# A change to a kernel

A Trainium2 kernel in raw Bass for eight cores. Each change is traced through the code before it is run; then its result is given, and at the end why.

## The inputs

From the reference program:

~~~python
kernel_name = 'mk_seq_preln_d1_jaxref_r8_187753'
_drawn_inputs = setup_inputs
def setup_inputs(seed: int=0):
    np.random.seed(seed)
    _w = jnp.asarray
    def _L0_attn_setup():
        import jax, jax.numpy as jnp
        import numpy as np
        N, L, D_IN, H, HD, D_OUT = (4, 256, 128, 16, 64, 128)
        DIM = H * HD
        key = jax.random.key(seed)
        ks = jax.random.split(key, 5)
        s_in = 1.0 / np.sqrt(D_IN)
        s_d = 1.0 / np.sqrt(DIM)
        return {'data': jax.random.normal(ks[0], (N, L, D_IN), jnp.float32), 'W_qkv': jax.random.uniform(ks[1], (D_IN, 3 * DIM), jnp.float32, -s_in, s_in), 'b_qkv': jax.random.uniform(ks[2], (3 * DIM,), jnp.float32, -s_in, s_in), 'W_out': jax.random.uniform(ks[3], (DIM, D_OUT), jnp.float32, -s_d, s_d), 'b_out': jax.random.uniform(ks[4], (D_OUT,), jnp.float32, -s_d, s_d)}
    _L0_attn_in = _L0_attn_setup()
    def _L0_ffn_setup():
        import jax, jax.numpy as jnp
        import numpy as np
        E = 8
        H = 128
        M = 256
        K = 2
        SE = 1
        BSZ, SEQ = (2, 128)
        W_SCALE = 0.02
        key = jax.random.key(seed)
        ks = jax.random.split(key, 9)
        return {'x': jax.random.normal(ks[0], (BSZ, SEQ, H), jnp.float32), 'gate_w': jax.random.normal(ks[1], (E, H), jnp.float32) * W_SCALE, 'beta': jnp.zeros((E,), jnp.float32), 'gate_proj_w': jax.random.normal(ks[2], (E, H, M), jnp.float32) * W_SCALE, 'up_proj_w': jax.random.normal(ks[3], (E, H, M), jnp.float32) * W_SCALE, 'down_proj_w': jax.random.normal(ks[4], (E, M, H), jnp.float32) * W_SCALE, 'shared_gate_w': jax.random.normal(ks[5], (SE, H, M), jnp.float32) * W_SCALE, 'shared_up_w': jax.random.normal(ks[6], (SE, H, M), jnp.float32) * W_SCALE, 'shared_down_w': jax.random.normal(ks[7], (SE, M, H), jnp.float32) * W_SCALE}
    _L0_ffn_in = _L0_ffn_setup()
    _d = {'L0_attn_data': _L0_attn_in['data'], 'L0_attn_W_qkv': _L0_attn_in['W_qkv'], 'L0_attn_b_qkv': _L0_attn_in['b_qkv'], 'L0_attn_W_out': _L0_attn_in['W_out'], 'L0_attn_b_out': _L0_attn_in['b_out'], 'L0_ffn_gate_w': _L0_ffn_in['gate_w'], 'L0_ffn_beta': _L0_ffn_in['beta'], 'L0_ffn_gate_proj_w': _L0_ffn_in['gate_proj_w'], 'L0_ffn_up_proj_w': _L0_ffn_in['up_proj_w'], 'L0_ffn_down_proj_w': _L0_ffn_in['down_proj_w'], 'L0_ffn_shared_gate_w': _L0_ffn_in['shared_gate_w'], 'L0_ffn_shared_up_w': _L0_ffn_in['shared_up_w'], 'L0_ffn_shared_down_w': _L0_ffn_in['shared_down_w']}
    _x0 = _d['L0_attn_data']
    _d['L0_attn_data'] = jax.random.normal(jax.random.fold_in(jax.random.key(seed), 1), (8, 512, 128), dtype=_x0.dtype)
    del _x0
    return _d
def setup_inputs(seed=0):
    import zlib
    import numpy as np
    out = dict(_drawn_inputs(seed))
    spreads = {'L0_ffn_beta': (0.0, 0.8)}
    factors = {'L0_attn_W_qkv': 3.154,
     'L0_attn_b_out': 3.063,
     'L0_ffn_gate_w': 8.0,
     'L0_ffn_gate_proj_w': 8.0,
     'L0_ffn_up_proj_w': 8.0,
     'L0_ffn_down_proj_w': 8.0,
     'L0_ffn_shared_gate_w': 6.906,
     'L0_ffn_shared_up_w': 6.82,
     'L0_ffn_shared_down_w': 6.831}
    for name, (base, spread) in spreads.items():
        noise = np.random.default_rng([zlib.crc32(name.encode()), seed]).standard_normal(out[name].shape)
        drawn = base * np.exp(spread * noise) if base else spread * noise
        out[name] = jnp.asarray(drawn.astype(out[name].dtype))
    for name, factor in factors.items():
        out[name] = (out[name] * factor).astype(out[name].dtype)
    return out
~~~

## The kernel

This version passes the check below. Parts that the changes do not touch are left out, as marked.

~~~python
from contextlib import ExitStack
import numpy as np
import concourse.bacc as bacc
import concourse.mybir as mybir
from concourse.bass_utils import run_bass_kernel_spmd
F32, F32R, F16, U32 = mybir.dt.float32, mybir.dt.float32r, mybir.dt.float16, mybir.dt.uint32
ALU, ACT, AX = mybir.AluOpType, mybir.ActivationFunctionType, mybir.AxisListType
NCORES = 8
P = 128
L = 512
D = 128
HD = 64
NPAIR = 8
DIM = 2 * HD * NPAIR
KT = L // P
NE, M = 8, 256
MT = M // P
NEXP = NE + 1
WE = 2 * M + MT * D
# ... lines 20 to 24 left out
def build_program():
# ... lines 26 to 29 left out
    xt_in = given("xt", (D, L))
    wqk_in = given("wqk", (D, NPAIR, 2, P))
    wv_in = given("wv", (D, DIM))
    wo_in = given("wo", (P, NPAIR, D))
    bias_in = given("bias", (P, 3 * NPAIR + 1))
    gate_in = given("gate", (P, 2 * NE))
    exp_in = given("experts", (NEXP, P, WE))
    out_t = nc.dram_tensor("out_t", (D, L), F32, kind="ExternalOutput").ap()
    ctx = ExitStack()
    with ctx:
# ... lines 40 to 45 left out
        def bank(name, cols=512):
            return ctx.enter_context(nc.psum_tensor(name, [P, cols], F32))
        def wait(eng, s, n):
            if n > 0:
                eng.wait_ge(s, n)
        xn = sb("xn", [P, KT, D], F32)
        xT = sb("xT", [P, 2, L], F32R)
        xT_hi, xT_lo = xT[:, 0], xT[:, 1]
        yT = sb("yT", [P, L], F32)
        raw = sb("raw", [P, 2 * DIM + DIM + NPAIR * D], F32)
        raw_qk = raw[:, 0:2 * DIM].rearrange("p (r s d) -> p r s d", r=NPAIR, s=2)
        raw_v = raw[:, 2 * DIM:3 * DIM]
        raw_wo = raw[:, 3 * DIM:].rearrange("p (r d) -> p r d", r=NPAIR)
        raw_exp = [raw[:, i * WE:(i + 1) * WE] for i in range(RAW_SLOTS)]
        wqk = sb("wqk_s", [P, NPAIR, 2, 2, P], F32R)
        wv = sb("wv_s", [P, 2, DIM], F32R)
        wo = sb("wo_s", [P, NPAIR, 2, D], F32R)
        w_exp = sb("w_exp", [P, NEXP, 2, WE], F32R)
        qk = sb("qk", [P, 2, 2, 4, L], F32R)
# ... lines 65 to 70 stand in the diff
        k_first, q_second, k_second = e32[:, 1, 0:L], e32[:, 0, 0:L], e32[:, 0, L:]
        o_sb = sb("o_sb", [P, KT, P], F32)
        m_row = sb("m_row", [2 * KT, P], F32R)
        mx = sb("mx", [P, 2, KT], F32)
        ones_first = w_exp[:, NEXP - 1, 0, 0:P]
        m_first = w_exp[:, NEXP - 1, 0, P:P + L]
        rec = sb("rec", [P, KT], F32)
        ident = sb("ident", [P, P], F32)
        bias = sb("bias_s", [P, 3 * NPAIR + 1], F32)
# ... lines 80 to 90 left out
        both = sb("both", [P, KT, 2, NE], F32)
# ... lines 92 to 98 left out
        hf = prob32[:, 0:4 * L].rearrange("p (b m q) -> p b m q", b=2, m=MT)
        cb = prob32[:, 4 * L:6 * L].rearrange("p (b q) -> p b q", b=2)
        o_out = prob32[:, 6 * L:7 * L]
        cT = nat[:, 0, 0]
        sel = nat[:, 0, 1:3].rearrange("r j (e m) -> r (j e) m", m=P)
        o_chan = raw[:, (RAW_SLOTS - 1) * WE:(RAW_SLOTS - 1) * WE + L]
        qk_pair, ox_pair = bank("qk_bank", 2 * L), bank("ox_bank", 2 * L)
        qv_bank, k_bank = qk_pair[:, 0:L], qk_pair[:, L:]
        o_bank, x_bank = ox_pair[:, 0:L], ox_pair[:, L:]
        s_bank = [bank(f"scores{i}", 2 * L) for i in range(2)]
        quarter = [b[:, s * L:(s + 1) * L] for b in s_bank for s in range(2)]
        H = L // 2
# ... lines 111 to 116 stand in the diff
        s_cst, s_oz, s_sel, s_eps, s_stat, s_mv, s_lv, s_rstd, s_xn = sems("identity o_zeros selectors eps stats mean_var log_var rstd normalised")
        s_tr, s_xh, s_xl, s_x2 = sems("x_transposed x_hi x_lo residual_by_tokens")
        s_whi, s_wsp = sems("w_hi w_split")
        s_v, s_vh, s_vl, s_ones, s_k2 = sems("v_done v_hi v_lo v_ones k2_ones")
        s_q, s_k, s_kf, s_ot, s_y, s_mt = sems("q_done k_done first_copies ot_done y_done mt_done")
        s_mm, s_sm, s_pv, s_exp = sems("max_mm scores_done pv_done exp_done")
        s_qh, s_kh, s_oh, s_mr = sems("q_hi k_hi o_hi mrow")
        s_ql, s_kl, s_ol, s_mx, s_on, s_rec, s_ya, s_pl, s_pd = sems("q_lo k_lo o_lo maxed o_norm o_rec y_acc p_lo p_lo_vector")
# ... lines 125 to 128 left out
        s_eh, s_el, s_ev = sems("expert_hi expert_lo expert_lo_vector")
# ... lines 130 to 139 left out
        def split3(pe, out_ap, sta_hi, sta_lo, mov_hi, mov_lo, start=True, stop=True):
            pe.matmul(out_ap, sta_hi, mov_hi, start=start, stop=False)
            pe.matmul(out_ap, sta_hi, mov_lo, start=False, stop=False)
            return pe.matmul(out_ap, sta_lo, mov_hi, start=False, stop=stop)
        x2_bank = (qv_bank, x_bank)
        xT_bank = (o_bank, quarter[1], quarter[1], o_bank)
        def ln_tiles(g):
            for i in range(HT):
                t = (g % 2) * HT + i
# ... lines 149 to 152 left out
        def ln_aggr(dve, g):
            dve.wait_ge(s_stat, HT * (g + 1))
            for t, _ in ln_tiles(g):
                dve.bn_aggr(mv[:, t, :], stats[:, t, :]).then_inc(s_mv, 1)
        def ln_rstd(act, g):
            ts = slice((g % 2) * HT, (g % 2 + 1) * HT)
            act.wait_ge(s_mv, HT * (g + 1))
            act.activation(logvar[:, ts], mv[:, ts, 1], ACT.Ln, bias=eps[:, 0:1]).then_inc(s_lv, 1)
            act.wait_ge(s_lv, g + 1)
            act.activation(rstd[:, ts], logvar[:, ts], ACT.Exp, scale=-0.5).then_inc(s_rstd, 1)
        def ln_norm(dve, g):
            dve.wait_ge(s_rstd, g + 1)
            for t, src in ln_tiles(g):
                dve.tensor_scalar(xn[:, t, :], src, mv[:, t, 0:1], rstd[:, t:t + 1],
                                  ALU.subtract, ALU.mult).then_inc(s_xn, 1)
        def ln_transpose(pe, g):
            for i, (t, _) in enumerate(ln_tiles(g)):
                pe.wait_ge(s_xn, HT * g + i + 1)
                last = pe.transpose(xT_bank[g][:, i * P:(i + 1) * P], xn[:, t, :], ident[:, :])
            last.then_inc(s_tr, 1)
# ... lines 173 to 175 left out
        def xT_low(dve, g):
            dve.wait_ge(s_xh, g + 1)
            dve.tensor_tensor(xT_lo[:, HALF[g % 2]], xT_bank[g][:, 0:H],
                              xT_hi[:, HALF[g % 2]].bitcast(F32), ALU.subtract).then_inc(s_xl, 1)
        FIRST, SECOND = 2, 4
        w_parts = [(wqk[:, 0, :, 0, :], wqk[:, 0, :, 1, :], raw_qk[:, 0]),
# ... lines 182 to 185 left out
                   (wo[:, :, 0, :], wo[:, :, 1, :], raw_wo)]
        def weight_hi(act, n):
            hi, _, src = w_parts[n]
            act.wait_ge(s_wr[n], 16)
            act.activation(hi, src, ACT.Copy).then_inc(s_whi, 1)
        def weight_lo(eng, n):
            hi, lo, src = w_parts[n]
            eng.wait_ge(s_whi, n + 1)
            eng.tensor_tensor(lo, src, hi.bitcast(F32), ALU.subtract).then_inc(s_wsp, 1)
        def expert_hi(act, n):
            act.wait_ge(s_er[n % RAW_SLOTS], 16 * (n // RAW_SLOTS + 1))
            act.activation(w_exp[:, n, 0], raw_exp[n % RAW_SLOTS], ACT.Copy).then_inc(s_eh, 1)
        def expert_lo(eng, n, part=slice(0, WE)):
            eng.wait_ge(s_eh, n + 1)
            return eng.tensor_tensor(w_exp[:, n, 1, part], raw_exp[n % RAW_SLOTS][:, part],
                                     w_exp[:, n, 0, part].bitcast(F32), ALU.subtract)
        def load_expert(sp, n):
            if n < RAW_SLOTS:
                sp.wait_ge(s_wsp, 4 if n == 0 else len(w_parts))
            else:
                sp.wait_ge(s_el, n - RAW_SLOTS + 1)
            sp.dma_start(raw_exp[n % RAW_SLOTS], exp_in[n]).then_inc(s_er[n % RAW_SLOTS], 16)
        VCHUNKS, VH, VT = 8, 4, 2
        def v_chunk(i):
            heads, tiles = (i // 2) * VH, (i % 2) * VT
            return slice(heads, heads + VH), slice(tiles, tiles + VT)
        def v_bank(i):
            return (qv_bank, k_bank, x_bank, x_bank)[i] if i < 4 else qv_bank
        def v_bank4(i):
            return v_bank(i)[:, :].rearrange("p (t h d) -> p t h d", t=VT, d=HD)
        def v_at(i, part):
            hs, ts = v_chunk(i)
            return v_hl[:, ts, hs, (slice(0, HD), slice(HD + 1, VD))[part]]
        def max_pair(u, j):
            if u == 0:
                return s_bank[j % 2]
            return (ox_pair, qk_pair)[j % 2]
        def mt_at(u, h=0):
            if u == 0:
                return (o_bank[0:1, :], x_bank[0:HD + 1, :])[h]
            return k_bank[0:2 * KT, 0:P]
# ... lines 227 to 234 left out
        tail_o_bank = (o_bank, k_bank, o_bank, quarter[2])
        tail_ot_bank = (quarter[0], k_bank)
# ... lines 237 to 239 left out
        def qk_bank(u, s):
            return (o_bank, x_bank)[s] if u == 1 else (qv_bank, k_bank)[s]
        def pe_qk(pe, u):
            pe.wait_ge(s_wsp, u + 1 if u < FIRST else 4 if u < SECOND else 5)
            for s in range(2):
                w = wqk[:, u, s]
                if s == 1 and u > 1:
                    pe.wait_ge(s_mr, u + 1)
                split3(pe, qk_bank(u, s), w[:, 0], w[:, 1], xT_hi, xT_lo).then_inc((s_q, s_k)[s], 1)
        def pe_v(pe, i):
            hs, ts = v_chunk(i)
            cols = slice(hs.start * HD, hs.stop * HD)
            for j in range(VT):
                t = slice((ts.start + j) * P, (ts.start + j + 1) * P)
                last = split3(pe, v_bank(i)[:, j * VH * HD:(j + 1) * VH * HD], xT_hi[:, t], xT_lo[:, t],
                              wv[:, 0, cols], wv[:, 1, cols])
            last.then_inc(s_v, 1)
        def pe_max_first(pe, h, j):
            hs = slice(h * HD, (h + 1) * HD)
            for i in range(2):
                t = 2 * j + i
                pe.matmul(s_bank[j][:, i * L:(i + 1) * L], nat[hs, 0, 0, t * P:(t + 1) * P], nat[hs, 0, 2, :],
                          start=True, stop=True).then_inc(s_mm, 1)
        def pe_max(pe, u, j):
            for h in range(2):
                hs = slice(h * HD, (h + 1) * HD)
                pe.matmul(max_pair(u, j)[:, h * L:(h + 1) * L], nat[hs, u % 2, 0, j * P:(j + 1) * P], nat[hs, u % 2, 2, :],
                          start=True, stop=True).then_inc(s_mm, 1)
        def pe_mt_first(pe, h):
            for t in range(KT):
                last = pe.transpose(mt_at(0, h)[:, t * P:(t + 1) * P], o_sb[:, t, 0:(1, HD + 1)[h]], ident[:, :])
            last.then_inc(s_mt, 1)
        def pe_mt(pe, u):
            pe.wait_ge(s_mx, 4 * u + 4)
            pe.transpose(mt_at(u), mx[:, :, :], ident[:, :]).then_inc(s_mt, 1)
        def pe_scores_first(pe, i):
            h, half = piece(i)
            hs = slice(h * HD, (h + 1) * HD)
            dst = [s_bank[i % 2][:, j * L:(j + 1) * L] for j in range(2)]
            wait(pe, s_exp, i - 1)
            for j in range(2):
                ts = slice((2 * half + j) * P, (2 * half + j + 1) * P)
                split3(pe, dst[j], nat[hs, 0, 2, ts], nat[hs, 0, 3, ts], nat[hs, 0, 0, :], nat[hs, 0, 1, :], stop=False)
            pe.wait_ge(s_mr, h + 1)
            for j in range(2):
                last = pe.matmul(dst[j], ones_first[hs, :], m_first[hs, :], start=False, stop=True)
            last.then_inc(s_sm, 1)
        def pe_scores(pe, u, i):
            h, half = piece(i)
            wait(pe, s_exp, 4 * u + i - 1)
            pe.wait_ge(s_put[h][u % 2], put_count(u))
            pe.wait_ge(s_mp[h], 16 * u)
            R = HD + 1
            tiles, qs = (range(HT * half, HT * (half + 1)), slice(0, L)) if u < LAST else (range(KT), HALF[half])
            for at, t in enumerate(tiles):
                ts = slice(t * P, (t + 1) * P)
                n = qs.stop - qs.start
                dst = s_bank[i % 2][:, at * n:(at + 1) * n]
                pe.matmul(dst, k1[:, u % 2, h, ts], q1[:, u % 2, h, qs], start=True, stop=False)
                last = pe.matmul(dst, k2[0:R, u % 2, h, ts], q2[0:R, u % 2, h, qs], start=False, stop=True)
            last.then_inc(s_sm, 1)
        def pe_pv(pe, u, h, qs, bank=o_bank, first=0):
            for q in qs:
                dst = bank[:, (q - first) * (HD + 1):(q - first + 1) * (HD + 1)]
                for t in range(KT):
                    hi = prob[:, 0, h, t, q * P:(q + 1) * P]
                    lo = prob[:, 1, h, t, q * P:(q + 1) * P]
                    v = v_hl[:, t, 2 * u + h, :]
                    pe.matmul(dst, hi, v[:, 0:HD + 1], start=(t == 0), stop=False)
                    pe.matmul(dst[:, 0:HD], hi, v[:, HD + 1:], start=False, stop=False)
                    last = pe.matmul(dst, lo, v[:, 0:HD + 1], start=False, stop=(t == KT - 1))
            return last
        def pe_pv_first(pe, u, h):
            for i in range(2):
                wait_low(pe, 4 * u + 2 * h + i)
            if h == 0:
                pe.wait_ge(s_vl, 2 * (u // 2) + 2)
# ... lines 317 to 323 stand in the diff
                last = pe.transpose(ot_bank(u)[:, t * P:(t + 1) * P], o_sb[:, t, :], ident[:, :])
# ... lines 325 to 332 stand in the diff
            pe.wait_ge(s_qh, 1)
            pe.wait_ge(s_kh, 1)
            pe_max_first(pe, 0, 0)
            pe_max_first(pe, 0, 1)
            pe.wait_ge(s_wsp, 3)
            pe.wait_ge(s_ql, 1)
            pe_v(pe, 0)
            pe.wait_ge(s_mx, 1)
            pe_max_first(pe, 1, 0)
            pe.wait_ge(s_kf, 1)
            pe_v(pe, 1)
            pe.wait_ge(s_mx, 2)
# ... lines 345 to 347 left out
            pe.wait_ge(s_mx, 3)
            pe.wait_ge(s_kl, 1)
            pe.wait_ge(s_of, 3)
            pe_scores_first(pe, 0)
            pe.wait_ge(s_mx, 4)
# ... lines 353 to 355 left out
            pe.wait_ge(s_qh, 2)
            pe.wait_ge(s_kh, 2)
            pe.wait_ge(s_mr, 2)
            pe_max(pe, 1, 0)
            pe_scores_first(pe, 2)
            pe.wait_ge(s_vl, 2)
            pe_max(pe, 1, 1)
            pe.wait_ge(s_mx, 5)
            pe_max(pe, 1, 2)
            pe_scores_first(pe, 3)
            pe.wait_ge(s_mx, 6)
            pe_max(pe, 1, 3)
            pe.wait_ge(s_mx, 7)
            pe.wait_ge(s_ones, 1)
            pe_pv_first(pe, 0, 0)
            pe_pv(pe, 0, 0, range(KT)).then_inc(s_pv, 1)
            pe_mt(pe, 1)
            pe_qk(pe, 2)
# ... lines 374 to 462 stand in the diff
            wait_low(pe, 4 * LAST + n)
            if n < 3:
                pe.wait_ge(s_on, 2 * LAST - 1 + n)
            else:
                pe.wait_ge(s_exp, 4 * NPAIR)
            pe_pv(pe, LAST, h, range(j * HT, (j + 1) * HT), tail_o_bank[n], j * HT).then_inc(s_pv, 1)
        def pe_tail_ot(pe, j):
            pe.wait_ge(s_on, 2 * LAST + 3 + j)
            if j == 0:
                pe.wait_ge(s_exp, 4 * LAST + 3)
            for i in range(HT):
                last = pe.transpose(tail_ot_bank[j][:, i * P:(i + 1) * P], o_sb[:, j * HT + i, :], ident[:, :])
            last.then_inc(s_ot, 1)
        def pe_tail_x2(pe, j):
            pe.wait_ge(s_oc, j + 1)
            for i in range(HT):
                ts = slice((j * HT + i) * P, (j * HT + i + 1) * P)
                dst = x2_bank[j][:, i * D:(i + 1) * D]
                last = pe.matmul(dst, o_chan[:, ts], raw_wo[:, LAST], start=False, stop=(i == HT - 1))
            last.then_inc(s_x2, 1)
        def pe_tail(pe):
            pe_scores(pe, LAST, 1)
            pe.wait_ge(s_mr, LAST + 2)
            pe_pv_first(pe, LAST - 1, 1)
            pe_pv(pe, LAST - 1, 1, range(KT), k_bank).then_inc(s_pv, 1)
            pe_y(pe, LAST - 2)
# ... lines 489 to 503 stand in the diff
            pe_tail_ot(pe, 1)
            pe_tail_x2(pe, 0)
            keep_warm(pe, quarter[1], 2)
            pe_tail_x2(pe, 1)
# ... lines 508 to 512 left out
        def act_hi(act, u, s):
            act.wait_ge((s_q, s_k)[s], u + 1)
            if u == 2:
                act.wait_ge(s_sm, 4)
            elif u > 2:
                for h in range(2):
                    act.wait_ge(s_put[h][u % 2], put_count(u - 2))
            act.activation(nat[:, u % 2, 2 * s], qk_bank(u, s), ACT.Identity,
                           bias=bias[:, s * NPAIR + u:s * NPAIR + u + 1]).then_inc((s_qh, s_kh)[s], 1)
        def act_copy(act, dst, u, s):
            b = s * NPAIR + u
            act.activation(dst, qk_bank(u, s), ACT.Identity, bias=bias[:, b:b + 1]).then_inc(s_kf, 1)
        def act_vh(act, i):
            act.wait_ge(s_v, i + 1)
            act.activation(v_at(i, 0), v_bank4(i), ACT.Copy).then_inc(s_vh, 1)
        def prob_at(u, i, part):
            h, half = piece(i)
            if u < LAST:
                return prob[:, part, h, HT * half:HT * (half + 1), :]
            return prob[:, part, h, :, HALF[half]]
        router_steps = []
        def by_tile(u, t):
            return t.rearrange("p (t q) -> p t q", t=HT if u < LAST else KT)
        def act_exp(act, u, i):
            n, h = 4 * u + i, piece(i)[0]
            act.wait_ge(s_sm, n + 1)
            if n >= 2:
                wait_low(act, n - 2)
            wait(act, s_pv, 2 * u + h - 1)
            act.activation(e32[:, i % 2, :], s_bank[i % 2][:, :], ACT.Exp, scale=SCALE)
            act.activation(prob_at(u, i, 0), by_tile(u, s_bank[i % 2][:, :]), ACT.Exp, scale=SCALE).then_inc(s_exp, 1)
        def p_low(eng, u, i):
            eng.wait_ge(s_exp, 4 * u + i + 1)
            lows = s_pd if 4 * u + i in LOW_VECTOR else s_pl
# ... lines 547 to 554 stand in the diff
            act.wait_ge(s_el, RAW_SLOTS)
            act.activation(o_chan[:, HALF[j]], tail_ot_bank[j][:, 0:H], ACT.Identity,
# ... lines 557 to 564 stand in the diff
                                     scalar=bias[:, s * NPAIR + u:s * NPAIR + u + 1],
                                     in1=nat[:, u % 2, 2 * s].bitcast(F32), op0=ALU.add,
                                     op1=ALU.subtract).then_inc((s_ql, s_kl)[s], 1)
        def dve_vl(dve, i):
            dve.wait_ge(s_vh, i + 1)
            dve.tensor_tensor(v_at(i, 1), v_bank4(i), v_at(i, 0), ALU.subtract).then_inc(s_vl, 1)
        def dve_max(dve, u, j):
            if j == 0 and u > 1:
                dve.wait_ge(s_mt, u + 1)
            dve.wait_ge(s_mm, 8 * u + 2 * j + 2)
            out = mx[:, :, j] if u > 0 else o_sb[:, (j % 2) * 2:(j % 2) * 2 + 2, (j // 2) * HD]
            dve.reduce_max(out, max_pair(u, j)[:, :].rearrange("p (b k) -> p b k", b=2), AX.X).then_inc(s_mx, 1)
        def dve_mr_first(dve, h):
            dve.wait_ge(s_mt, h + 1)
            row = slice(h * HD, h * HD + 1)
            dve.tensor_scalar(m_first[row, :], mt_at(0, h)[row, :], -1.0, SHIFT, ALU.mult, ALU.add).then_inc(s_mr, 1)
        def dve_mr(dve, u):
            dve.wait_ge(s_mt, u + 2)
            for h in range(2):
                wait(dve, s_mp[h], 16 * (u - 1))
            dve.tensor_scalar(m_row[:, :], mt_at(u), -1.0, SHIFT, ALU.mult, ALU.add).then_inc(s_mr, 1)
        def dve_norm(dve, u, h, src, ts, n):
            dve.wait_ge(s_pv, n + 1)
            wait(dve, s_on, n)
            o3 = src.rearrange("p (q d) -> p q d", d=HD + 1)
            tiles = ts.stop - ts.start
            dve.reciprocal(rec[:, ts].unsqueeze(2), o3[:, :, HD:HD + 1]).then_inc(s_rec, 1)
            dve.wait_ge(s_rec, n + 1)
            wait(dve, s_ot, u)
            dve.tensor_tensor(o_sb[:, ts, h * HD:(h + 1) * HD], o3[:, :, 0:HD],
# ... lines 595 to 609 stand in the diff
            for j in range(3):
                dve_max(dve, 0, j)
            dve.wait_ge(s_of, 3)
            dve_mr_first(dve, 0)
            dve_max(dve, 0, 3)
            dve_vl(dve, 0)
            dve_mr_first(dve, 1)
            dve_vl(dve, 1)
            for j in range(4):
                dve_max(dve, 1, j)
            dve_mr(dve, 1)
            dve_norm_head(dve, 0, 0)
            dve.wait_ge(s_ql, 2)
            dve.wait_ge(s_kl, 2)
# ... lines 624 to 678 stand in the diff
                ln_stats(dve, 2 + j)
                ln_aggr(dve, 2 + j)
            for j in range(2):
# ... lines 682 to 684 left out
        def put(sp, u, h):
            sp.wait_ge(s_ql, u + 1)
            sp.wait_ge(s_kh, u + 1)
# ... lines 688 to 694 left out
            sp.wait_ge(s_kl, u + 1)
# ... lines 696 to 700 left out
        c_bank, y_bank = qv_bank, x_bank
        lg_bank = k_bank[:, 0:KT * NE].rearrange("p (t e) -> p t e", e=NE)
        ct_bank = o_bank[:, :]
        end_bank = (o_bank, c_bank)
        def logits(pe, j):
            for t in range(j * HT, (j + 1) * HT):
                ts = slice(t * P, (t + 1) * P)
                last = split3(pe, k_bank[:, t * NE:(t + 1) * NE], xT_hi[:, ts], xT_lo[:, ts], gsp[:, 0, :], gsp[:, 1, :])
            return last
        def bcast(pe, n):
            pe.wait_ge(s_sel, 2)
            pe.wait_ge(s_cx, 1)
            wait(pe, m_cr, n - 1)
# ... lines 714 to 719 left out
        def up_gate(pe, n, k, cols=slice(0, L)):
            g = slice(k * P, (k + 1) * P)
            wait(pe, m_silu, MT * (n - 1) + k + 1)
            return split3(pe, g_bank[k][:, cols], w_exp[:, n, 0, g], w_exp[:, n, 1, g], xT_hi[:, cols], xT_lo[:, cols])
        def up_value(pe, n, k, cols=slice(0, L)):
            u = slice(M + k * P, M + (k + 1) * P)
            wait(pe, m_h, MT * (n - 1) + k + 1)
            return split3(pe, u_bank[k][:, cols], w_exp[:, n, 0, u], w_exp[:, n, 1, u], xT_hi[:, cols], xT_lo[:, cols])
        def up(pe, n):
            wait_split(pe, n)
            if n == NEXP - 1:
# ... lines 731 to 735 left out
            for k in range(MT):
                up_gate(pe, n, k).then_inc(m_g, 1)
                if k == 0 and n == 1:
                    pe.wait_ge(s_rt, router_steps[0])
                    pe.wait_ge(s_cz, 1)
                    for t in range(KT):
                        last = pe.transpose(ct_bank[:, t * P:(t + 1) * P],
                                            c_pad[:, t].bitcast(F32), ident[:, :])
                    last.then_inc(s_ct, 1)
# ... lines 745 to 753 left out
        def down(pe, n):
            if n < NEXP - 1:
                for k in range(MT):
                    last = down_half(pe, n, k, y_bank, slice(0, L), False, n == NEXP - 2 and k == MT - 1)
                last.then_inc(m_dn, 1)
            else:
                pe.wait_ge(m_cr, NEXP - 1)
# ... lines 761 to 765 left out
        def h_high(act, n, k):
            act.wait_ge(m_h, MT * n + k + 1)
            wait(act, m_dn, n - 1)
            act.activation(h_sp[:, n % 2, 0, k], hf[:, n % 2, k], ACT.Copy).then_inc(m_hh, 1)
        LOW_POOL = (NEXP - 2, MT - 1)
        def h_low(eng, n, k):
# ... lines 772 to 774 left out
            eng.tensor_tensor(hs[:, 1, k], hf[:, n % 2, k], hs[:, 0, k].bitcast(F32), ALU.subtract).then_inc(lows, 1)
        def wait_h_low(eng, n, k):
            if (n, k) == LOW_POOL:
                eng.wait_ge(m_pl, 1)
            else:
                wait(eng, m_hl, MT * n + k + 1 - ((n, k) > LOW_POOL))
        EARLY = LAST - 1
        LATE = range(EARLY, NEXP)
        with nc.Block() as block:
            @block.sync
            def _(sp):
# ... lines 786 to 789 left out
                sp.dma_start(bias[:, :], bias_in).then_inc(s_bias, 16)
# ... lines 791 to 795 left out
                sp.dma_start(yT[:, :], xt_in).then_inc(s_xt, 16)
# ... lines 797 to 808 left out
                for n in range(NPAIR - 1, NEXP):
# ... lines 810 to 815 left out
            def _(pool):
# ... lines 817 to 825 left out
                pool.tensor_tensor(sel16[:, :], ident[:, 0:NE], ident[:, NE:2 * NE], ALU.add).then_inc(s_sel, 1)
                pool.memset(w_exp[:, NEXP - 1, 0, 0:P + L].bitcast(F32), 0.0).then_inc(s_of, 1)
# ... lines 828 to 834 left out
                pool.tensor_tensor(nat[:, 0, 3], k_first, nat[:, 0, 2].bitcast(F32), ALU.subtract).then_inc(s_kl, 1)
                pool.wait_ge(s_kf, 2)
                pool.wait_ge(s_ql, 1)
                pool.tensor_tensor(nat[:, 1, 1], q_second, nat[:, 1, 0].bitcast(F32), ALU.subtract).then_inc(s_ql, 1)
                pool.wait_ge(s_kf, 3)
                pool.tensor_tensor(nat[:, 1, 3], k_second, nat[:, 1, 2].bitcast(F32), ALU.subtract).then_inc(s_kl, 1)
                for n in (3, 4):
                    weight_lo(pool, n)
                for i in range(4):
                    p_low(pool, 0, i)
# ... lines 845 to 848 left out
                pool.tensor_tensor(gsp[:, 1, :], gate[:, 0:NE], gsp[:, 0, :].bitcast(F32), ALU.subtract).then_inc(s_gs, 1)
                for u in range(1, LAST):
                    for i in range(4):
                        if 4 * u + i not in LOW_VECTOR:
                            p_low(pool, u, i)
# ... lines 854 to 857 left out
                for i in (1, 2):
                    p_low(pool, LAST, i)
                pool.wait_ge(s_v, VCHUNKS)
                pool.memset(c_pad.bitcast(F32), 0.0).then_inc(s_cz, 1)
                pool.wait_ge(s_mm, 8 * LAST)
                for h in range(2):
                    pool.wait_ge(s_put[h][0], put_count(LAST - 1))
# ... lines 865 to 871 stand in the diff
                for n in range(1, NEXP - 1):
                    pool.wait_ge(m_cr, n)
                    for k in range(MT):
                        pool.wait_ge(m_silu, MT * n + k + 1)
                        wait(pool, m_h, MT * (n - 1) + k + 1)
# ... lines 877 to 879 left out
            def _(dve):
# ... lines 881 to 888 left out
                ln_norm(dve, 0)
                ln_norm(dve, 1)
                xT_low(dve, 0)
# ... lines 892 to 899 stand in the diff
                def step(ins):
                    ins.then_inc(s_rt, 1)
                    steps[0] += 1
# ... lines 903 to 907 left out
                n = step(dve.tensor_tensor(zb, lg_bank, by_expert(gate[:, NE:]), ALU.add))
# ... lines 909 to 914 left out
                plus = step(dve.tensor_scalar(sig, sig, 1.0, None, ALU.add))
# ... lines 916 to 923 left out
                n = step(dve.tensor_tensor(mask, both[:, :, 0, :], both[:, :, 1, :], ALU.add))
# ... lines 925 to 930 left out
                n = step(dve.tensor_tensor(c_hl[:, :, 1, :], cw, c_hl[:, :, 0, :].bitcast(F32), ALU.subtract))
                router_steps.append(n)
                for n in range(NEXP):
                    for k in range(MT):
                        dve.wait_ge(m_u, MT * n + k + 1)
                        weighted = 0 < n < NEXP - 1
# ... lines 937 to 944 left out
                        part = slice((n - 1) % 2 * (WE // 2), ((n - 1) % 2 + 1) * (WE // 2))
                        expert_lo(dve, LATE[(n - 1) // 2], part).then_inc(s_ev, 1)
                    if (n, 1) != LOW_POOL:
# ... lines 948 to 954 stand in the diff
                    dve.tensor_tensor(o_out[:, HALF[j]], end_bank[j][:, HALF[j]], cb[:, (NEXP - 1) % 2, HALF[j]], ALU.mult).then_inc(s_wt, 1)
                for j in range(2):
                    dve.wait_ge(s_wt, j + 1)
                    dve.tensor_tensor(o_out[:, HALF[j]], o_out[:, HALF[j]], yT[:, HALF[j]], ALU.add).then_inc(s_o, 1)
            @block.scalar
            def _(act):
# ... lines 961 to 969 left out
                for s in range(2):
                    act_hi(act, 0, s)
                weight_hi(act, 2)
                act_copy(act, k_first, 0, 1)
                act_hi(act, 1, 0)
                act_copy(act, q_second, 1, 0)
                act_hi(act, 1, 1)
                act_copy(act, k_second, 1, 1)
                for i in range(2):
                    act_vh(act, i)
                weight_hi(act, 3)
                weight_hi(act, 4)
                act.wait_ge(s_kl, 2)
                for i in range(4):
                    act_exp(act, 0, i)
                weight_hi(act, 5)
                for s in range(2):
                    act_hi(act, 2, s)
                act_vh(act, 2)
# ... lines 989 to 1018 stand in the diff
                act_exp(act, LAST, 1)
                act_exp(act, LAST, 2)
                act_oh(act, LAST - 1)
                act_exp(act, LAST, 3)
# ... lines 1023 to 1031 left out
                def silu(n, k):
# ... lines 1033 to 1035 left out
                    elif n == 1:
                        act.wait_ge(m_h, k + 1)
                    act.activation(sl[:, k], g_bank[k], ACT.Silu).then_inc(m_silu, 1)
                def c_read(n):
                    act.wait_ge(m_cb, n)
                    wait(act, m_sc, MT * (n - 2))
# ... lines 1042 to 1045 left out
                for n in range(1, NEXP):
# ... lines 1047 to 1053 left out
                    if n % 2 == 1 and n <= 2 * len(LATE):
                        expert_hi(act, LATE[n // 2])
                    h_high(act, n, 0)
                h_high(act, NEXP - 1, 1)
            @block.tensor
            def _(pe):
                pe.wait_ge(s_cst, 2)
                keep_warm(pe, k_bank, 15)
                ln_transpose(pe, 0)
                keep_warm(pe, k_bank, 2)
                ln_transpose(pe, 1)
# ... lines 1065 to 1073 stand in the diff
                for j in range(2):
                    pe.wait_ge(s_xl, 3 + j)
                    last = logits(pe, j)
                last.then_inc(s_lg, 1)
                up(pe, 0)
                pe.wait_ge(s_osp, 2)
                split3(pe, y_bank[:, :], wo[:, LAST, 0], wo[:, LAST, 1], oT[:, 0], oT[:, 1], stop=False)
                up(pe, 1)
                down(pe, 0)
                for n in range(2, NEXP):
# ... lines 1084 to 1086 left out
                down(pe, NEXP - 1)
    return nc
_PROGRAM = {}
def kernel(L0_attn_data, L0_attn_W_qkv, L0_attn_b_qkv, L0_attn_W_out, L0_attn_b_out, L0_ffn_gate_w,
# ... lines 1091 to 1096 left out
    wqk = w_qkv[:, :2 * DIM].reshape(D, 2, NPAIR, P).transpose(0, 2, 1, 3)
    bias = np.concatenate([b_qkv.reshape(3 * NPAIR, P).T, np.asarray(L0_attn_b_out).reshape(D, 1)], axis=1)
# ... lines 1099 to 1102 left out
    down = every[2].reshape(NEXP, MT, P, D).swapaxes(1, 2).reshape(NEXP, P, MT * D)
    shared = {
        "wqk": np.ascontiguousarray(wqk),
        "wv": np.ascontiguousarray(w_qkv[:, 2 * DIM:]),
        "wo": np.ascontiguousarray(partition_first(np.asarray(L0_attn_W_out))),
        "bias": np.ascontiguousarray(bias),
# ... lines 1109 to 1117 left out
~~~

## The check

Each version is built for the chip and then run in the instruction-level simulator with its race detector on. The run must end, and the outputs must be finite and agree with the reference within bounds. A version can fail by a data race, a semaphore race, a deadlock, NaN or inf, wrong values, a read of memory that it has not written, or a refusal by the build. The simulator fills memory that was never written with NaN and refuses most reads of bytes that still belong to an earlier tile.

## Change 1, to the kernel above

~~~diff
--- before.py
+++ after.py
@@ -65,6 +65,7 @@
         q1, q2, k1, k2 = (qk[:, :, :, j] for j in range(4))
         nat = sb("nat", [P, 2, 4, L], F32R)
         oT = sb("oT", [P, 2, L], F32R)
+        kept = w_exp[:, NEXP - 3:, :, :].rearrange("p n s w -> p (n s w)")
         v_hl = sb("v_hl", [P, KT, 2 * NPAIR, VD], F16)
         prob = sb("prob", [P, 2, 2, KT, L], F16)
         e32 = sb("e32", [P, 2, 2 * L], F32)
@@ -111,6 +112,9 @@
         HALF = [slice(j * H, (j + 1) * H) for j in range(2)]
         HT = KT // 2
         LAST = NPAIR - 1
+        KEPT = 4
+        def oT_at(u):
+            return kept[:, u * 2 * L:(u + 1) * 2 * L].rearrange("p (s q) -> p s q", s=2) if u < KEPT else oT
         s_x = sems("x_in0 x_in1")
         s_xt, s_bias, s_gate = sems("xt_in bias_in gate_in")
         s_wr = sems("raw_qk0_in raw_qk1_in raw_v_in raw_qk_second_in raw_qk_rest_in raw_wo_in")
@@ -317,7 +321,7 @@
             if (u, h) != (LAST - 1, 1):
                 wait(pe, s_on, 2 * u + h)
         def ot_bank(u):
-            return x_bank if u < LAST - 1 else qv_bank
+            return x_bank if u < LAST - 2 else qv_bank
         def pe_ot(pe, u):
             pe.wait_ge(s_on, 2 * u + 2)
             for t in range(KT):
@@ -325,8 +329,10 @@
             last.then_inc(s_ot, 1)
         def pe_y(pe, u):
             pe.wait_ge(s_ol, u + 1)
-            pe.wait_ge(s_wsp, len(w_parts))
-            split3(pe, x_bank[:, :], wo[:, u, 0], wo[:, u, 1], oT[:, 0], oT[:, 1]).then_inc(s_y, 1)
+            o = oT_at(u)
+            last = split3(pe, x_bank[:, :], wo[:, u, 0], wo[:, u, 1], o[:, 0], o[:, 1], start=(u == KEPT), stop=(u == LAST - 1))
+            if u >= KEPT:
+                last.then_inc(s_y, 1)
         def pe_unit_first(pe):
             pe_qk(pe, 0)
             pe_qk(pe, 1)
@@ -374,89 +380,49 @@
             pe_v(pe, 2)
             pe.wait_ge(s_k2, 1)
             pe_scores(pe, 1, 0)
-        def pe_max_early(pe, w, on, ya, vl):
-            pe.wait_ge(s_qh, w + 1)
-            pe.wait_ge(s_kh, w + 1)
-            pe.wait_ge(s_on, on)
-            wait(pe, s_ya, ya)
-            wait(pe, s_vl, vl)
-            pe_max(pe, w, 0)
-            pe.wait_ge(s_ql, w + 1)
-            pe.wait_ge(s_kl, w + 1)
-            pe_max(pe, w, 1)
-        def pe_max_late(pe, v, on, ol, vl):
-            pe.wait_ge(s_mx, 4 * v + 1)
-            pe.wait_ge(s_on, on)
-            wait(pe, s_ol, ol)
+        def pe_max_early(pe, u, v):
+            pe.wait_ge(s_qh, v + 1)
+            pe.wait_ge(s_kh, v + 1)
+            pe.wait_ge(s_on, 2 * u - 1)
+            if u == 1:
+                pe.wait_ge(s_vl, 3)
+            else:
+                pe.wait_ge(s_ol, u - 1)
+            pe_max(pe, v, 0)
+            pe.wait_ge(s_ql, v + 1)
+            pe.wait_ge(s_kl, v + 1)
+            pe_max(pe, v, 1)
+        def pe_max_late(pe, u, v):
+            pe.wait_ge(s_on, 2 * u)
             pe_max(pe, v, 2)
             pe.wait_ge(s_mx, 4 * v + 2)
-            wait(pe, s_vl, vl)
             pe_max(pe, v, 3)
-        def pe_unit_second(pe):
-            u, v, w = 1, 2, 3
-            pe_max_early(pe, v, 1, 0, 3)
+        def pe_unit(pe, u):
+            v, w = u + 1, u + 2
+            pe_max_early(pe, u, v)
             pe_scores(pe, u, 1)
             pe.wait_ge(s_mx, 4 * v + 1)
-            pe_pv_first(pe, 0, 1)
-            pe_pv(pe, 0, 1, range(KT)).then_inc(s_pv, 1)
+            pe_pv_first(pe, u - 1, 1)
+            pe_pv(pe, u - 1, 1, range(KT)).then_inc(s_pv, 1)
             pe_scores(pe, u, 2)
-            pe_max_late(pe, v, 2, 0, 0)
+            pe_max_late(pe, u, v)
             pe_scores(pe, u, 3)
             pe.wait_ge(s_mx, 4 * v + 3)
-            pe_ot(pe, 0)
+            if w < NPAIR:
+                pe_v(pe, u + 2)
+            else:
+                pe.wait_ge(s_wsp, len(w_parts))
+                pe_y(pe, KEPT)
+                pe_y(pe, 0)
             pe_pv_first(pe, u, 0)
-            pe_pv(pe, u, 0, range(KT)).then_inc(s_pv, 1)
+            pe_pv(pe, u, 0, range(HT))
             pe_mt(pe, v)
-            pe_qk(pe, w)
-            pe.wait_ge(s_ol, 1)
-            pe_v(pe, 3)
-            pe_scores(pe, v, 0)
-        def pe_unit_third(pe):
-            u, v, w = 2, 3, 4
-            pe_max_early(pe, v, 3, 0, 4)
-            pe_scores(pe, u, 1)
-            pe_max_late(pe, v, 3, 1, 0)
-            pe_scores(pe, u, 2)
-            pe.wait_ge(s_mx, 4 * v + 3)
-            pe_y(pe, 0)
-            pe_pv_first(pe, u - 1, 1)
-            pe_pv(pe, u - 1, 1, range(KT)).then_inc(s_pv, 1)
-            pe_mt(pe, v)
-            pe_qk(pe, w)
-            pe_scores(pe, u, 3)
-            pe_max_early(pe, w, 2 * u, u - 1, 0)
-            pe_unit_end(pe, u)
-        def pe_unit(pe, u):
-            v, w = u + 1, u + 2
-            pe_max_late(pe, v, 2 * u - 1, u - 1, u + 2 if u <= LAST - 1 else 0)
-            pe_scores(pe, u, 1)
-            pe.wait_ge(s_mx, 4 * v + 3)
-            pe_y(pe, u - 2)
-            pe_mt(pe, v)
+            pe_pv(pe, u, 0, range(HT, KT)).then_inc(s_pv, 1)
+            if w < NPAIR:
+                pe.wait_ge(s_vl, u + 3)
+            pe_ot(pe, u - 1)
             if w < NPAIR:
                 pe_qk(pe, w)
-            pe_pv_first(pe, u - 1, 1)
-            pe_pv(pe, u - 1, 1, range(KT)).then_inc(s_pv, 1)
-            if w == NPAIR:
-                pe_scores(pe, u, 2)
-                pe_ot(pe, u - 1)
-                pe_scores(pe, u, 3)
-                pe_pv_first(pe, u, 0)
-                pe_pv(pe, u, 0, range(KT)).then_inc(s_pv, 1)
-                pe_scores(pe, v, 0)
-                return
-            pe_scores(pe, u, 2)
-            pe_max_early(pe, w, 2 * u, u - 1, 0)
-            pe_scores(pe, u, 3)
-            pe_unit_end(pe, u)
-        def pe_unit_end(pe, u):
-            v, w = u + 1, u + 2
-            pe.wait_ge(s_mx, 4 * w + 1)
-            pe_ot(pe, u - 1)
-            pe_pv_first(pe, u, 0)
-            pe_pv(pe, u, 0, range(KT)).then_inc(s_pv, 1)
-            pe.wait_ge(s_mx, 4 * w + 2)
-            pe_v(pe, u + 2)
             pe_scores(pe, v, 0)
         def pe_tail_pv(pe, h, j):
             n = 2 * h + j
@@ -489,15 +455,17 @@
             pe_scores(pe, LAST, 2)
             pe_ot(pe, LAST - 1)
             pe_scores(pe, LAST, 3)
+            pe_y(pe, 1)
             pe_tail_pv(pe, 0, 0)
             pe_tail_pv(pe, 0, 1)
-            pe.wait_ge(s_ya, LAST - 1)
+            pe_y(pe, 2)
+            pe_y(pe, 3)
             pe_y(pe, LAST - 1)
             pe_tail_pv(pe, 1, 0)
             keep_warm(pe, quarter[1], 3)
             pe_tail_pv(pe, 1, 1)
             pe_tail_ot(pe, 0)
-            pe.wait_ge(s_ya, LAST)
+            pe.wait_ge(s_ya, 1)
             for t in range(KT):
                 pe.matmul(x2_bank[t // HT][:, (t % HT) * D:(t % HT + 1) * D], yT[:, t * P:(t + 1) * P], ident[:, :],
                           is_transpose=True, start=(t % HT == 0), stop=False)
@@ -547,8 +515,8 @@
             eng.tensor_tensor(prob_at(u, i, 1), by_tile(u, e32[:, i % 2, :]), prob_at(u, i, 0), ALU.subtract).then_inc(lows, 1)
         def act_oh(act, u):
             act.wait_ge(s_ot, u + 1)
-            wait(act, s_y, u)
-            act.activation(oT[:, 0], ot_bank(u)[:, :], ACT.Identity,
+            wait(act, s_y, u - KEPT)
+            act.activation(oT_at(u)[:, 0], ot_bank(u)[:, :], ACT.Identity,
                            bias=bias[:, 2 * NPAIR + u:2 * NPAIR + u + 1]).then_inc(s_oh, 1)
         def act_oc(act, j):
             act.wait_ge(s_ot, LAST + j + 1)
@@ -557,8 +525,8 @@
                            bias=bias[:, 2 * NPAIR + LAST:2 * NPAIR + LAST + 1]).then_inc(s_oc, 1)
         def dve_ol(dve, u):
             dve.wait_ge(s_oh, u + 1)
-            dve.scalar_tensor_tensor(out=oT[:, 1], in0=ot_bank(u)[:, :], scalar=bias[:, 2 * NPAIR + u:2 * NPAIR + u + 1],
-                                     in1=oT[:, 0].bitcast(F32), op0=ALU.add, op1=ALU.subtract).then_inc(s_ol, 1)
+            dve.scalar_tensor_tensor(out=oT_at(u)[:, 1], in0=ot_bank(u)[:, :], scalar=bias[:, 2 * NPAIR + u:2 * NPAIR + u + 1],
+                                     in1=oT_at(u)[:, 0].bitcast(F32), op0=ALU.add, op1=ALU.subtract).then_inc(s_ol, 1)
         def dve_lo(dve, u, s):
             dve.wait_ge((s_qh, s_kh)[s], u + 1)
             dve.scalar_tensor_tensor(out=nat[:, u % 2, 2 * s + 1], in0=qk_bank(u, s),
@@ -595,15 +563,11 @@
                               rec[:, ts].unsqueeze(2).to_broadcast([P, tiles, HD]), ALU.mult).then_inc(s_on, 1)
         def dve_norm_head(dve, u, h, bank=o_bank):
             dve_norm(dve, u, h, bank[:, 0:KT * (HD + 1)], slice(0, KT), 2 * u + h)
-        def dve_ya(dve, u):
-            dve.wait_ge(s_y, u + 1)
-            if u == 0:
-                dve.wait_ge(s_xt, 16)
-                dve.scalar_tensor_tensor(out=yT[:, :], in0=x_bank[:, :], scalar=bias[:, 3 * NPAIR:], in1=yT[:, :],
-                                         op0=ALU.add, op1=ALU.add).then_inc(s_ya, 1)
-                return
-            dve.wait_ge(s_ya, u)
-            dve.tensor_tensor(yT[:, :], x_bank[:, :], yT[:, :], ALU.add).then_inc(s_ya, 1)
+        def dve_ya(dve):
+            dve.wait_ge(s_y, LAST - KEPT)
+            dve.wait_ge(s_xt, 16)
+            dve.scalar_tensor_tensor(out=yT[:, :], in0=x_bank[:, :], scalar=bias[:, 3 * NPAIR:], in1=yT[:, :],
+                                     op0=ALU.add, op1=ALU.add).then_inc(s_ya, 1)
         def dve_unit_first(dve):
             dve_lo(dve, 0, 0)
             dve.wait_ge(s_oz, 1)
@@ -624,55 +588,34 @@
             for s in range(2):
                 dve_lo(dve, 2, s)
             dve_vl(dve, 2)
-        def dve_unit_second(dve):
-            dve_max(dve, 2, 0)
-            dve_max(dve, 2, 1)
-            dve_norm_head(dve, 0, 1)
-            dve_max(dve, 2, 2)
-            dve_max(dve, 2, 3)
-            dve_mr(dve, 2)
-            dve_norm_head(dve, 1, 0)
-            dve_ol(dve, 0)
-            for s in range(2):
-                dve_lo(dve, 3, s)
-            dve_vl(dve, 3)
-            dve_max(dve, 3, 0)
-            dve_max(dve, 3, 1)
         def dve_unit(dve, u):
             v, w = u + 1, u + 2
+            dve_max(dve, v, 0)
+            dve_max(dve, v, 1)
+            dve_norm_head(dve, u - 1, 1)
             dve_max(dve, v, 2)
             dve_max(dve, v, 3)
-            dve_mr(dve, v) if u > 2 else dve_ya(dve, u - 2)
-            dve_ya(dve, u - 2) if u > 2 else dve_mr(dve, v)
-            if w < NPAIR and u > 2:
+            dve_mr(dve, v)
+            if w < NPAIR:
+                dve_vl(dve, u + 2)
+            dve_norm_head(dve, u, 0)
+            if w == NPAIR:
+                p_low(dve, u, 3)
+            dve_ol(dve, u - 1)
+            if w < NPAIR:
                 for s in range(2):
                     dve_lo(dve, w, s)
-            dve_norm_head(dve, u - 1, 1)
-            if w == NPAIR:
-                p_low(dve, u, 3)
-                dve_norm_head(dve, u, 0)
-                dve_ol(dve, u - 1)
-                return
-            if u == 2:
-                for s in range(2):
-                    dve_lo(dve, w, s)
-            dve_max(dve, w, 0)
-            dve_max(dve, w, 1)
-            dve_norm_head(dve, u, 0)
-            dve_ol(dve, u - 1)
-            dve_vl(dve, u + 2)
         def dve_tail_norm(dve, h, j):
             dve_norm(dve, LAST, h, tail_o_bank[2 * h + j][:, 0:HT * (HD + 1)], slice(j * HT, (j + 1) * HT), 2 * LAST + 2 * h + j)
         def dve_tail(dve):
             p_low(dve, LAST, 0)
             dve_norm_head(dve, LAST - 1, 1, k_bank)
-            dve_ya(dve, LAST - 2)
             dve_tail_norm(dve, 0, 0)
             dve_ol(dve, LAST - 1)
             dve_tail_norm(dve, 0, 1)
             p_low(dve, LAST, 3)
             dve_tail_norm(dve, 1, 0)
-            dve_ya(dve, LAST - 1)
+            dve_ya(dve)
             dve_tail_norm(dve, 1, 1)
             for j in range(2):
                 dve.wait_ge(s_x2, j + 1)
@@ -865,7 +808,7 @@
                 pool.wait_ge(s_sel, 1)
                 pool.tensor_copy(sel, sel16[:, :].unsqueeze(2).to_broadcast([P, NE, P])).then_inc(s_sel, 1)
                 pool.wait_ge(s_oc, 2)
-                pool.wait_ge(s_y, LAST)
+                pool.wait_ge(s_y, LAST - KEPT)
                 pool.tensor_copy(oT[:, 0], o_chan).then_inc(s_osp, 1)
                 pool.wait_ge(s_osp, 1)
                 pool.tensor_tensor(oT[:, 1], o_chan, oT[:, 0].bitcast(F32), ALU.subtract).then_inc(s_osp, 1)
@@ -892,8 +835,7 @@
                 xT_low(dve, 1)
                 dve.wait_ge(s_bias, 16)
                 dve_unit_first(dve)
-                dve_unit_second(dve)
-                for u in range(2, LAST):
+                for u in range(1, LAST):
                     dve_unit(dve, u)
                 dve_tail(dve)
                 steps = [0]
@@ -948,7 +890,7 @@
                         h_low(dve, n, 1)
                 dve.wait_ge(m_dn, NEXP - 1)
                 dve.tensor_tensor(yT[:, :], y_bank[:, :], yT[:, :], ALU.add).then_inc(s_ya, 1)
-                dve.wait_ge(s_ya, LAST + 1)
+                dve.wait_ge(s_ya, 2)
                 dve.wait_ge(m_cr, NEXP - 1)
                 for j in range(2):
                     dve.wait_ge(m_end, j + 1)
@@ -989,30 +931,15 @@
                 act_exp(act, 1, 0)
                 for u in range(1, LAST):
                     act_exp(act, u, 1)
-                    if u == 1:
-                        expert_hi(act, u - 1)
-                        act_exp(act, u, 2)
-                        act_exp(act, u, 3)
-                        act_oh(act, u - 1)
+                    expert_hi(act, u - 1)
+                    act_exp(act, u, 2)
+                    if u + 2 < VCHUNKS:
+                        act_vh(act, u + 2)
+                    act_exp(act, u, 3)
+                    act_oh(act, u - 1)
+                    if u + 2 < NPAIR:
                         for s in range(2):
                             act_hi(act, u + 2, s)
-                    elif u == 2:
-                        act_exp(act, u, 2)
-                        expert_hi(act, u - 1)
-                        for s in range(2):
-                            act_hi(act, u + 2, s)
-                        act_exp(act, u, 3)
-                        act_oh(act, u - 1)
-                    else:
-                        if u + 2 < NPAIR:
-                            for s in range(2):
-                                act_hi(act, u + 2, s)
-                        expert_hi(act, u - 1)
-                        act_exp(act, u, 2)
-                        act_exp(act, u, 3)
-                        act_oh(act, u - 1)
-                    if u + 2 < VCHUNKS:
-                        act_vh(act, u + 2)
                     if u + 1 < LAST:
                         act_exp(act, u + 1, 0)
                 act_exp(act, LAST, 0)
@@ -1065,9 +992,7 @@
                 keep_warm(pe, k_bank, 8)
                 pe.wait_ge(s_xl, 2)
                 pe_unit_first(pe)
-                pe_unit_second(pe)
-                pe_unit_third(pe)
-                for u in range(3, LAST):
+                for u in range(1, LAST):
                     pe_unit(pe, u)
                 pe_tail(pe)
                 pe.wait_ge(s_gs, 3)
~~~

### Trace

1. Hunks in order.
 - `kept`: an alias of `w_exp` for experts 6, 7 and 8. `KEPT = 4`; `oT_at(u)` gives a kept slot for u<4, else `oT`.
 - `ot_bank`: x_bank for u<5, otherwise qv_bank.
 - `pe_y`: all units accumulate in x_bank, start at u=4, stop at u=6; `s_y` only for u>=4.
 - `pe_max_early`, `pe_max_late`, `pe_unit`: one schedule for u=1..6, with `pe_v(u+2)` moved to follow `pe_scores(u,3)`.
 - `pe_tail`: y(1), y(2), y(3) added; `s_ya` waits reduced.
 - `act_oh`, `dve_ol`: use `oT_at`. `dve_ya`: once.
 - `dve_unit`, ACT loop: reordered. Pool waits `s_y` 3; final `s_ya` is 2.

2. Size of `kept`. WE = 2*256 + 2*128 = 768 floats; one expert is 2*768 = 1536, three are 4608. Four slots take 4*2*512 = 4096. It fits, and no allocation grows.

3. Does `kept` collide with `ones_first` and `m_first`? Those are floats 3072..3711 of `kept`, inside slot u=3 (3072..4095). Their last reader is `pe_scores_first(3)` in the first unit. `act_oh(3)` runs in unit 4 after `s_ot` 4, which PE raises much later in its own order, and matmuls complete in program order. This closes on `act.wait_ge(s_ot, u + 1)`.

4. Do expert weights overwrite `kept` too early? `expert_hi(act, u - 1)` for u=1..6 writes experts 0..5. Experts 6..8 come from `LATE`, in the ACT loop over n from 1, whose SiLU work needs PE's `up` after `pe_tail`. The SiLU wait lines are partly left out, but PE's reads of `kept` all lie in or before `pe_tail`. No fault is visible.

5. Accumulation in x_bank. PE order: y(4), y(0) in unit 6; y(5), y(1), y(2), y(3), y(6) in the tail. All seven units appear once, start on the first and stop on the last. A start elsewhere in that bank would clear the bits. After y(4): pv(6,0) goes to o_bank, mt(7) to k_bank, ot(5) and ot(6) to qv_bank, pv(6,1) to k_bank, tail pv to o_bank/k_bank/o_bank/quarter[2]. None touches x_bank. Before y(4), x_bank held half of `max_pair(7,2)` (ox_pair); `s_mx` 4*7+3 = 31 means j=2 is reduced. That wait covers exactly this write.

6. `s_y` counts. Increments come from y(4), y(5), y(6), so 1, 2, 3. `act_oh(5)` waits 1, `act_oh(6)` waits 2, `dve_ya` and Pool wait 3 = LAST-KEPT. `oT` is thus not overwritten before its reader ends.

7. Could the tail deadlock? y(6) needs `s_ol` 7: `dve_ol(6)` follows `dve_tail_norm(0,0)`, which needs `s_pv` 15 from tail pv 0, and PE issues that before y(6). `act_oh(6)` needs `s_ot` 7 and `s_y` 2, both earlier on PE. `dve_ya` sits after the (1,0) norm, whose pv follows y(6). PE's `s_ya` 1 comes after pv(1,1), with p_low(7,3) already issued by DVE before `dve_ya`. No cycle. The transposes restart x_bank only after `s_ya` 1.

8. Unit loop on ACT: `act_vh(u+2)` stands before `act_exp(u,3)`. It needs `pe_v(u+2)`, which follows `pe_scores(u,3)`, whose wait is `s_exp` 4u+2, met by exp(u,1). No cycle. For u=1..5 `pe_v` gives chunks 3..7; with 0..2 from the first unit all eight are made.

9. Banks in the moved `pe_v`. The lines are:
 `pe_max_late(pe, u, v)`, `pe_scores(pe, u, 3)`, `pe.wait_ge(s_mx, 4 * v + 3)`, `pe_v(pe, u + 2)`.
 `v_bank(i)` is x_bank for i=3 and qv_bank for i>=4. `max_pair(v,3)` is `(ox_pair, qk_pair)[1]` = qk_pair, whose first half is qv_bank.
 `s_mx` counts: `dve_max(u,j)` makes it 4u+j+1 (unit 0: 1..4, unit 1: 5..8, unit 2: 9..12). So 4v+3 says j=2 is reduced; j=3 needs 4v+4.

10. First trip, u=1, v=2: `pe_v(3)` writes x_bank. That bank held max(2,2), reduced at `s_mx` 11. The wait is 11. Safe.

11. Trip u=2, v=3: `pe_v(4)` writes qv_bank. PE wrote max(3,3) into qk_pair just before; DVE reads it with `reduce_max(... max_pair(u, j) ...)` and raises `s_mx` to 16. PE waits only for 15. Is there another wait that implies 16? `pe_v` itself has none. `pe_scores(2,3)` waits `s_exp` 10, `s_put` for unit 2 and `s_mp[h]` 32. `s_exp` 10 comes from act_exp(2,1), which depends on scores, lows and an earlier pv. The put and m_row semaphores concern unit 2, not the maxima of unit 3. None follows the reduce of max(3,3). The first wait that includes it is in `pe_mt(v)`, `s_mx` 4v+4, issued after `pe_v`.

12. Effect: `split3` with start overwrites the first half of the max result and writes the bank while VectorE may read it. The Trainium skill's PSUM page makes TensorE write against VectorE read in one bank and quadrant a collision. Timing does not save it: four score matmuls separate the two, and DVE must stream 1024 PSUM columns. Trips u=3, 4, 5 (chunks 5, 6, 7) repeat it. The removed code waited `s_mx` 4w+2 before `pe_v`, after max(w,1) in the same pair; that protection is gone.

13. Remaining: ot(u-1) into x_bank for u=1 is guarded by `s_vl` 4. `pe_qk(w)` into qv_bank follows the `s_vl` wait for chunk u+2. ot(5) in qv_bank follows `pe_mt(7)`'s `s_mx` 32. These hold.

14. Weighing. The only fault found is the unordered pair PE `pe_v(4)` write against DVE `reduce_max` of max(3,3) in qv_bank, met in unit 2. It lacks order on every schedule, so the race detector should report it before any value is compared. The forecast is a data race on a PSUM bank.

Verdict before the run: it fails with a data race (chance of passing: 4 in 100).

### Result

The version failed with a data race.

~~~text
PsumBankConflict: PSUM bank conflict (core 0): PE WRITE(qk_bank) and the earlier DVE READ(qk_bank) both use PSUM bank 0, partitions 0-31, and nothing orders them: the earlier instruction is DVE instruction #54 and engine PE is only synchronized with DVE instructions through #53.
Prior Instruction I-510 : DVE TensorReduce wait:S[max_mm]>=32 out=[dt.float32@mx_set+3:[[8, 128], [4, 2]]] in=[dt.float32@qk_bank_set:[[1024, 128], [512, 2], [1, 512]]] op=AluOpType.max axis=AxisListType.X  update:S[maxed]++1
Current Instruction I-1793 :  PE Matmult wait:S[maxed]>=15 out=[dt.float32@qk_bank_set:[[1024, 128], [1, 256]]] in=[dt.float32r@wv_s_set+512:[[2048, 128], [1, 256]], dt.float32r@xT_set:[[1024, 128], [1, 128]]] start_tensor_calc=True stop_tensor_calc=False tile_size=(128, 128) tile_position=(0, 0) 
~~~

## Trying a fix

Step 11 names it. `S[max_mm]>=32` is `dve_max(3, 3)`, whose update makes `s_mx` 16; the matmul with `S[maxed]>=15` is `pe_v(4)` in unit 2. The same slip recurs for chunks 5 to 7, so the wait for `4 * v + 4` belongs directly before `pe_v`.

~~~diff
--- before.py
+++ after.py
@@ -410,4 +410,5 @@
             pe.wait_ge(s_mx, 4 * v + 3)
             if w < NPAIR:
+                pe.wait_ge(s_mx, 4 * v + 4)
                 pe_v(pe, u + 2)
             else:
~~~

The wait covers the last maximum in all five trips. No cycle appears: `dve_max(v, 3)` needs only matmuls and the `pe_pv` of unit `u - 1`, issued earlier, and `dve_mr` and `dve_vl` come after it. Later bank reuse looks ordered by `s_vl`, `s_mr`, `s_ol` and `s_on`. The main risk is a second fault hidden behind the first, likely around the kept slots or the left-out tail and expert lines. Chance of passing: 83 in 100.

The patched version passed the check.

The run confirms that the added wait cures the fault and exposes no second one in the simulator; the patched version was not run on a chip. In unit 1 it orders more than needed, since chunk 3 goes to `x_bank`, which 4v+3 frees. Given up is the overlap of `pe_v` with the last reduce. "needs only matmuls and the `pe_pv`" is false: `dve_max(v, 0)` before it also waits for `s_mt`, raised by earlier transposes. The conclusion that there is no cycle stands, since PE issues those transposes before the added wait.

## Why change 1 failed

The deciding rule comes from the Trainium skill's PSUM page: a TensorE write and a VectorE read on one bank and quadrant need a semaphore between them. Before the change, the wait for `4 * w + 2` ahead of `pe_v` supplied it for chunks 4 to 7. That page measured error 1004 and wrong read data when such accesses overlap, so a chip is exposed too; this kernel was not run on a chip.

The trace in hindsight. The forecast was right. Steps 9 and 11 decided it, and both hold. The repeats at u=3, 4, 5 (chunks 5, 6, 7) were not reached by the failing run, which stopped at the first; by the code they are the same fault, and the added wait covers them too. The patched version keeps `kept`, the `x_bank` accumulation and the tail order, which supports steps 2 to 8 in the simulator. Step 4 rested partly on left-out ACT lines.

To carry over. When a PSUM write is moved, find the last access by another engine to that bank and quadrant, and check that some wait before the write includes it: here a count of 4v+3 frees the `ox_pair` banks but not `qk_pair`.
